# A change to a kernel

A Trainium2 kernel in raw Bass. Each change is traced through the code before it is run; then its result is given, and at the end why.

## The inputs

From the reference program:

~~~python
kernel_name = 'mk_conv_seq_d4_conv_nchw1024_r4_b827c9'
~~~

The reference program's inputs, by name, type and shape:

~~~text
x: float32 [1, 256, 32, 32]
L0_conv_mask: float32 [1, 4, 8, 8]
L0_conv_w1: float32 [64, 64, 1, 1]
L0_conv_w2: float32 [64, 16, 3, 3]
L0_conv_w3: float32 [256, 16, 1, 1]
L1_conv_w1: float32 [64, 256, 1, 1]
L1_conv_gn1_scale: float32 [64]
L1_conv_gn1_bias: float32 [64]
L1_conv_w_off: float32 [27, 64, 3, 3]
L1_conv_b_off: float32 [27]
L1_conv_w2: float32 [64, 64, 3, 3]
L1_conv_gn2_scale: float32 [64]
L1_conv_gn2_bias: float32 [64]
L1_conv_w3: float32 [256, 64, 1, 1]
L1_conv_gn3_scale: float32 [256]
L1_conv_gn3_bias: float32 [256]
L2_conv_w1: float32 [64, 256, 1, 1]
L2_conv_b1: float32 [64]
L2_conv_w_off: float32 [18, 64, 3, 3]
L2_conv_b_off: float32 [18]
L2_conv_w2: float32 [64, 64, 3, 3]
L2_conv_b2: float32 [64]
L2_conv_w3: float32 [256, 64, 1, 1]
L2_conv_b3: float32 [256]
L3_conv_theta_w: float32 [16, 256]
L3_conv_theta_b: float32 [16]
L3_conv_phi_w: float32 [16, 256]
L3_conv_phi_b: float32 [16]
L3_conv_g_w: float32 [16, 256]
L3_conv_g_b: float32 [16]
L3_conv_w_w: float32 [256, 16]
L3_conv_w_b: float32 [256]
L3_conv_bn_gamma: float32 [256]
L3_conv_bn_beta: float32 [256]
~~~

## The kernel

This version passes the check below. Parts that the changes do not touch are left out, as marked.

~~~python
from contextlib import ExitStack
import concourse.bass as bass
from concourse import mybir
F32 = mybir.dt.float32
F32R = mybir.dt.float32r
I32 = mybir.dt.int32
ALU = mybir.AluOpType
ACT = mybir.ActivationFunctionType
P = 128
C = 256
CT = C // P
H = W = 32
N = H * W
HALF = N // 2
TILES = N // P
ROWS = P // W
HID = 64
TAPS = 9
TAPSETS = 6
DENSE = 2
GTAPS = TAPS - DENSE
PAIRS = GTAPS // 2
CHUNKS = DENSE * TILES
STEP = CHUNKS // TILES
SRING = 3
CORNERS = 4
PATCH = CORNERS * HID
PW = W + 2
GROUPS0 = 4
G0 = HID // GROUPS0
D = 16
EPS = 1e-5
MAGIC = 1.5 * 2.0 ** 23
SLOT = 32
RUN = N // P
RING = 5
TPAD = H
FIRST = [("w1c", CT * G0), ("w1m", CT * GROUPS0), ("mask", 64), ("w2c", TAPSETS * G0),
         ("w2m", GROUPS0), ("w3c", HID), ("w3m", GROUPS0), ("ident", P)]
SECOND = [("g2", P), ("g8", P), ("base", 3 * TILES * TAPS), ("dbase", 3 * CHUNKS), ("sel", 3 * DENSE),
# ... lines 41 to 45 left out
          ("bns", CT), ("bnb", CT)]
B_C1 = 0
B_OM = 2
B_W4 = 3
B_OFF = 4
B_ST = 4
B_D = 6
B_C3 = 4
def width(fields):
    return sum(n for _, n in fields)
def conv_chain(nc, x_in, first_in, second_in, wb_in, grid_in, out):
    with ExitStack() as ctx:
        def sb(name, shape, dt=F32):
            return ctx.enter_context(nc.sbuf_tensor(name, shape, dt))
        def sem(name):
            return ctx.enter_context(nc.semaphore(name))
        x0 = sb("x0", [P, CT, N])
        x1 = sb("x1", [P, CT, N])
        x2 = sb("x2", [P, CT, N])
# ... lines 65 to 68 left out
        fld = {}
# ... lines 70 to 74 left out
        ident = fld["ident"]
# ... lines 76 to 84 left out
        om_sb = sb("om_sb", [2 * SLOT + 2, N])
# ... lines 86 to 88 left out
        bias_pos = [sb(f"bias_pos{b}", [P, 3, TILES, TAPS]) for b in range(2)]
        pos = sb("pos", [P, 3, TILES * TAPS])
        low = sb("low", [P, 2, TILES * TAPS])
        row_y = sb("row_y", [P, TILES * TAPS])
# ... lines 93 to 97 left out
        idx = [sb(f"idx{b}", [P, TILES * TAPS], I32) for b in range(2)]
        G = sb("G", [P, RING, GTAPS, PATCH])
        GW = sb("GW", [P, CORNERS, GTAPS, HID])
        GA = sb("GA", [P, 2, 2, GTAPS, HID])
        dbias = [sb(f"dbias{b}", [P, 3, DENSE, TILES]) for b in range(2)]
        sel = sb("sel", [2 * SLOT + 2, DENSE, 3, P])
        V = sb("V", [P, TILES, DENSE, HID])
# ... lines 105 to 107 left out
        pos_y = sb("pos_y", [P, DENSE, N])
        near_y = sb("near_y", [P, 2, N])
        hat_y = sb("hat_y", [P, 2, N])
        S = sb("S", [P, SRING, N])
        sT = sb("sT", [P, 2, PAIRS + 1, P])
# ... lines 113 to 118 left out
        nb = sb("nb", [P, CT])
# ... lines 120 to 125 left out
        ps = ctx.enter_context(nc.psum_tensor("ps", [P, 8, 512], F32))
        table = [nc.dram_tensor(f"table{b}", (TPAD + N, PATCH), F32, kind="Internal").ap()
# ... lines 128 to 138 left out
        s_lo = [sem(f"s_lo{b}") for b in range(3)]
        s_bpos = sem("s_bpos")
        s_offw = sem("s_offw")
        s_omA, s_omD = sem("s_omA"), sem("s_omD")
        s_omc = sem("s_omc")
        s_c2 = [sem(f"s_c2_{b}") for b in range(3)]
        s_hid = [sem(f"s_hid{b}") for b in range(3)]
        s_c3 = [sem(f"s_c3_{b}") for b in range(3)]
        s_t = [sem(f"s_t{b}") for b in range(3)]
        s_xa = [sem(f"s_xa{b}") for b in range(3)]
        s_xd = [sem(f"s_xd{b}") for b in range(3)]
# ... lines 150 to 155 left out
        s_om = sem("s_om")
        s_ftA, s_ftD = sem("s_ftA"), sem("s_ftD")
        s_tab = [sem(f"s_tab{b}") for b in range(2)]
        s_pos, s_idx, s_dist, s_abs = sem("s_pos"), sem("s_idx"), sem("s_dist"), sem("s_abs")
        s_hat, s_sig, s_w4 = sem("s_hat"), sem("s_sig"), sem("s_w4")
        s_gather = [[sem(f"s_gather{b}_{t}") for t in range(TILES)] for b in range(2)]
        s_gw = sem("s_gw")
        s_ga = sem("s_ga")
        s_grid = sem("s_grid")
# ... lines 165 to 167 left out
        s_free = [sem(f"s_free{h}") for h in range(2)]
        s_nx = sem("s_nx")
        s_hx = sem("s_hx")
        s_hxm = sem("s_hxm")
        s_ny = sem("s_ny")
        s_hy = sem("s_hy")
        s_S = sem("s_S")
        s_dense = sem("s_dense")
        s_st = sem("s_st")
        s_sT = sem("s_sT")
# ... lines 178 to 182 left out
        def half(ap, h):
            return ap[:, h * HALF:(h + 1) * HALF]
# ... lines 185 to 188 left out
        def half_rows(h):
            return slice(1 + h * H // 2, 1 + (h + 1) * H // 2)
        def as_rows(ap):
            return ap.rearrange("p (y x) -> p y x", x=W)
        def quarter(m, h):
            return ps[:, B_C3 + 2 * m + h, :]
        QUARTERS = [(h, m) for h in range(2) for m in range(CT)]
        def job(b, tap=None, axis=0):
            first = b * (1 + 3 * DENSE)
            return first if tap is None else first + 1 + tap * (3 - b) + axis
        def table_view(tab, row, side):
            return tab[row:row + N, side * P:(side + 1) * P].rearrange("(p j) e -> p j e", j=RUN)
        def table_source():
            ap = feat_t[:, 0:RUN, :]
            return bass.AP(ap.tensor, ap.offset, [list(ap.ap[0]), [HID, RUN], [1, 2 * HID]])
        @block.sync
        def _(sp):
            sp.dma_start(first[:], first_in).then_inc(s_first, 16)
            sp.dma_start(x0[:, 1, :], x_in[1]).then_inc(s_x[1], 16)
            sp.dma_start(second[:], second_in).then_inc(s_second, 16)
            sp.dma_start(at_w[D:D + 1, :], wb_in).then_inc(s_wb, 16)
            sp.dma_start(om_sb[2 * SLOT:, :], grid_in).then_inc(s_grid, 16)
            sp.wait_ge(s_zero, 1)
            for b in range(2):
                sp.dma_start(table[b][0:TPAD, 0:P], zeros[:]).then_inc(s_tab[b], 16)
                sp.dma_start(table[b][N:N + TPAD, P:PATCH], zeros[:]).then_inc(s_tab[b], 16)
            for b in range(2):
                sp.wait_ge(s_ftA, b + 1)
                sp.wait_ge(s_ftD, b + 1)
                sp.dma_start(table_view(table[b], TPAD, 0), table_source()).then_inc(s_tab[b], 16)
            for q, (h, m) in enumerate(QUARTERS):
                if q % 2 == 0:
                    sp.wait_ge(s_yo, q + 1)
                    sp.dma_start(half(out[m], h), half(yo[:, m, :], h)).then_inc(s_out, 16)
            sp.wait_ge(s_out, 16 * len(QUARTERS))
        @block.gpsimd
        def _(pool):
            pool.memset(zeros[:], 0.0).then_inc(s_zero, 1)
            pool.memset(pad[:], 0.0).then_inc(s_const, 1)
            pool.memset(split[:].bitcast(F32), 0.0).then_inc(s_const, 1)
            for b in range(2):
                pool.memset(offw[b][:].bitcast(F32), 0.0).then_inc(s_const, 1)
            pool.memset(feat[:, N:], 0.0).then_inc(s_const, 1)
            pool.memset(half_neg[:], -0.5).then_inc(s_const, 1)
            pool.memset(th[:], 1.0).then_inc(s_const, 1)
            pool.wait_ge(s_first, 16)
            m8 = fld["mask"].rearrange("p (y x) -> p y x", x=8)
            pool.tensor_copy(mask_x[:].rearrange("p y (x r) -> p (y x) r", r=4),
                             fld["mask"][:, :, None].to_broadcast([P, 64, 4])).then_inc(s_mask, 1)
            pool.wait_ge(s_mask, 1)
            pool.tensor_copy(mask[:].rearrange("p (y r x) -> p y r x", r=4, x=W),
                             mask_x[:, :, None, :].to_broadcast([P, 8, 4, W])).then_inc(s_mask, 1)
            def power(norm, p, m):
                pool.wait_ge(s_var, norm)
                pool.tensor_tensor(rstd[0:p, 0:m], var[0:p, 0:m], half_neg[0:p, 0:m],
                                   ALU.pow).then_inc(s_pow, 1)
            def gathers(b):
                pool.wait_ge(s_idx, b + 1)
                pool.wait_ge(s_tab[b], 64)
                for t in range(TILES):
                    done = b * TILES + t
                    if done >= RING:
                        pool.wait_ge(s_gw, done - RING + 1)
                    for k in range(GTAPS):
                        n = t * TAPS + k
                        pool.indirect_dma_start(
                            out=G[:, done % RING, k, :], out_offset=None, in_=table[b],
                            in_offset=bass.IndirectOffsetOnAxis(ap=idx[b][:, n:n + 1], axis=0),
                        ).then_inc(s_gather[b][t], 16)
            power(1, HID, 1)
            gathers(0)
            power(2, HID, 1)
            power(3, P, CT)
            gathers(1)
            power(4, P, CT)
        @block.vector
        def _(dve):
            steps = [0]
            def then(ins):
                steps[0] += 1
                ins.then_inc(s_d, 1)
                dve.wait_ge(s_d, steps[0])
# ... lines 271 to 348 left out
            def split_image(b):
                for h in range(2):
# ... lines 351 to 353 left out
                    hi = split[0:HID, rows, 1:1 + W]
                    dve.tensor_copy(hi, src).then_inc(s_hi[b], 1)
                    dve.wait_ge(s_hi[b], h + 1)
                    dve.tensor_tensor(split[HID:P, rows, 1:1 + W], src, hi.bitcast(F32),
                                      ALU.subtract).then_inc(s_lo[b], 1)
            def sampling(b):
                axes = 3 - b
                dve.wait_ge(s_tr, b + 1)
                dve.tensor_copy(feat_t[:, RUN, :], ps[:, B_C1 + 1, 0:HID]).then_inc(s_ftD, 1)
                dve.wait_ge(s_omc, 2 * b + 2)
                dve.tensor_copy(half(om_sb[0:2 * SLOT], 1), ps[0:2 * SLOT, B_OFF + 1, :]).then_inc(s_omD, 1)
                dve.wait_ge(s_om, b + 1)
                if b:
                    dve.wait_ge(s_w4, 1)
                if not b:
                    dve.wait_ge(s_bpos, 5)
                om = ps[:, B_OM, :].rearrange("p (t s o) -> p t s o", s=2, o=SLOT)
                out_pos = pos[:, 0:axes].rearrange("p a (t k) -> p t a k", k=TAPS)
                for part, other in enumerate((bias_pos[b][:, 0:axes].rearrange("p a t k -> p t a k"),
                                              out_pos)):
                    dve.tensor_tensor(
                        out_pos, om[:, :, part, 0:axes * TAPS].rearrange("p t (a k) -> p t a k", k=TAPS),
                        other, ALU.add).then_inc(s_pos, 1)
                    dve.wait_ge(s_pos, 2 * b + part + 1)
                then(dve.tensor_scalar(low[:], pos[:, 0:2], -0.5, 0.0, ALU.add, ALU.max))
                then(dve.tensor_scalar(low[:], low[:], MAGIC, MAGIC + W - 2, ALU.add, ALU.min))
                then(dve.tensor_scalar(row_y[:], low[:, 1], MAGIC - TPAD // W, float(W), ALU.subtract, ALU.mult))
                dve.scalar_tensor_tensor(out=idx[b][:], in0=low[:, 0], scalar=MAGIC, in1=row_y[:],
                                         op0=ALU.subtract, op1=ALU.add).then_inc(s_idx, 1)
                dve.scalar_tensor_tensor(out=dist[:], in0=low[:], scalar=MAGIC, in1=pos[:, 0:2],
                                         op0=ALU.subtract, op1=ALU.subtract).then_inc(s_dist, 1)
                dve.wait_ge(s_hat, b + 1)
                hy = hat[:, :, 1, :]
                if b == 0:
                    dve.wait_ge(s_sig, 1)
                    then(dve.tensor_tensor(hat_m[:], hat[:, :, 1, :],
                                           sig[:, None, :].to_broadcast([P, 2, TILES * TAPS]), ALU.mult))
                    hy = hat_m[:]
                w4 = ps[:, B_W4, 0:TILES * TAPS * CORNERS].rearrange("p (n y x) -> p n y x", x=2, y=2)
                hx = hat[:, :, 0, :]
                dve.tensor_tensor(
                    w4, hx.rearrange("p r n -> p n r")[:, :, None, :].to_broadcast([P, TILES * TAPS, 2, 2]),
                    hy.rearrange("p r n -> p n r")[:, :, :, None].to_broadcast([P, TILES * TAPS, 2, 2]),
                    ALU.mult).then_inc(s_w4, 1)
                dve.wait_ge(s_w4, b + 1)
            def operand(dst, b, *which):
                for h in range(2):
                    dve.wait_ge(s_full[h], job(b, *which) + 1)
                    dve.tensor_copy(dst[h], ps[:, B_D + h, :]).then_inc(s_free[h], 1)
            def dense_tap(b, i):
                done = b * DENSE + i
                operand([half(pos_y[:, i], h) for h in range(2)], b, i, 1)
                dve.wait_ge(s_hx, done + 1)
                if b == 0:
                    for h in range(2):
                        dve.wait_ge(s_free[h], job(b, i, 2) + 1)
                    dve.tensor_tensor(hat_x[:, i], hat_x[:, i], mod_x[:], ALU.mult).then_inc(s_hxm, 1)
                    dve.wait_ge(s_hxm, i + 1)
            def weigh(b):
                Vf = V[:].rearrange("p t d e -> p (t d e)")
                operand([half(Vf, h) for h in range(2)], b)
                dense_tap(b, 0)
                for t in range(TILES):
                    done = b * TILES + t
                    if t == 2:
                        dense_tap(b, 1)
                    for c in range(STEP * t, STEP * (t + 1)):
                        cd = b * CHUNKS + c
                        dve.wait_ge(s_hy, cd + 1)
                        if cd >= SRING:
                            dve.wait_ge(s_dense, cd - SRING + 1)
                        dve.tensor_tensor(S[:, c % SRING], hat_y[:, c % 2], hat_x[:, c // TILES],
                                          ALU.mult).then_inc(s_S, 1)
                    dve.wait_ge(s_gather[b][t], 16 * GTAPS)
                    if done:
                        dve.wait_ge(s_ga, done)
                    w = ps[:, B_W4, t * TAPS * CORNERS:(t * TAPS + GTAPS) * CORNERS]
                    dve.tensor_tensor(
                        GW[:].rearrange("p c k e -> p k c e"),
                        G[:, done % RING].rearrange("p k (c e) -> p k c e", e=HID),
                        w.rearrange("p (k c) -> p k c", c=CORNERS)[:, :, :, None]
                        .to_broadcast([P, GTAPS, CORNERS, HID]), ALU.mult).then_inc(s_gw, 1)
                    dve.wait_ge(s_gw, done + 1)
                    if done >= 2:
                        dve.wait_ge(s_st, done - 1)
                    dve.tensor_tensor(GA[:, t % 2], GW[:, 0:2], GW[:, 2:4], ALU.add).then_inc(s_ga, 1)
            for h in range(2):
                dve.wait_ge(s_c1[1], h + 1)
                then(dve.bn_stats(st[0:HID, 0, h, :], ps[0:HID, B_C1 + h, :]))
# ... lines 443 to 489 left out
        def _(act):
# ... lines 491 to 495 left out
            def features(b, scale, bias):
                for h in range(2):
                    act.activation(half(feat, h), ps[0:HID, B_C1 + h, :], ACT.Relu,
                                   scale=scale, bias=bias).then_inc(s_pad[b], 1)
            def sampling(b):
                act.wait_ge(s_tr, b + 1)
                act.activation(feat_t[:, 0:RUN, :], ps[:, B_C1, :].rearrange("p (j e) -> p j e", e=HID),
                               ACT.Copy).then_inc(s_ftA, 1)
                act.wait_ge(s_ftA, b + 1)
                act.wait_ge(s_ftD, b + 1)
                act.dma_start(table_view(table[b], 0, 1), table_source()).then_inc(s_tab[b], 16)
                act.wait_ge(s_omc, 2 * b + 1)
                act.activation(half(om_sb[0:2 * SLOT], 0), ps[0:2 * SLOT, B_OFF, :], ACT.Copy).then_inc(s_omA, 1)
                if b == 0:
                    act.wait_ge(s_pos, 2)
                    act.activation(sig[:], pos[:, 2], ACT.Sigmoid).then_inc(s_sig, 1)
                act.wait_ge(s_dist, b + 1)
                for r in range(2):
                    act.activation(absd[:, r], dist[:], ACT.Abs, bias=float(r)).then_inc(s_abs, 1)
                act.wait_ge(s_abs, 2 * b + 2)
                act.activation(hat[:], absd[:], ACT.Relu, scale=-1.0, bias=1.0).then_inc(s_hat, 1)
            def dense_tap(b, i):
                done = b * DENSE + i
                if b:
                    act.wait_ge(s_S, (i + 1) * TILES)
                if done:
                    act.wait_ge(s_hx, done)
                for h in range(2):
                    act.wait_ge(s_full[h], job(b, i, 0) + 1)
                    act.activation(half(near_x, h), ps[:, B_D + h, :], ACT.Abs,
                                   bias=dbias[b][:, 0, i, 0:1]).then_inc(s_free[h], 1)
                act.wait_ge(s_free[0], job(b, i, 0) + 1)
                act.wait_ge(s_free[1], job(b, i, 0) + 1)
                act.activation(hat_x[:, i], near_x[:], ACT.Relu, scale=-1.0, bias=1.0).then_inc(s_hx, 1)
                if b == 0:
                    if i:
                        act.wait_ge(s_hxm, i)
                    for h in range(2):
                        act.wait_ge(s_full[h], job(b, i, 2) + 1)
                        act.activation(half(mod_x, h), ps[:, B_D + h, :], ACT.Sigmoid,
                                       bias=dbias[b][:, 2, i, 0:1]).then_inc(s_free[h], 1)
            def chunks(b, t):
                todo = range(STEP * t, STEP * (t + 1))
                for c in todo:
                    if b * CHUNKS + c >= 2:
                        act.wait_ge(s_hy, b * CHUNKS + c - 1)
                    act.activation(near_y[:, c % 2], pos_y[:, c // TILES], ACT.Abs,
                                   bias=dbias[b][:, 1, c // TILES, c % TILES:c % TILES + 1]).then_inc(s_ny, 1)
                for c in todo:
                    cd = b * CHUNKS + c
                    act.wait_ge(s_ny, cd + 1)
                    if cd >= 2:
                        act.wait_ge(s_S, cd - 1)
                    act.activation(hat_y[:, c % 2], near_y[:, c % 2], ACT.Relu,
                                   scale=-1.0, bias=1.0).then_inc(s_hy, 1)
            def samples(b):
                act.wait_ge(s_dbias, 2)
                dense_tap(b, 0)
                for h in range(2):
                    act.wait_ge(s_free[h], job(b, 0, 1) + 1)
                chunks(b, 0)
                for t in range(TILES):
                    done = b * TILES + t
                    if t == 2:
                        dense_tap(b, 1)
                        for h in range(2):
                            act.wait_ge(s_free[h], job(b, 1, 1) + 1)
                    if t + 1 < TILES:
                        chunks(b, t + 1)
                    act.wait_ge(s_st, done + 1)
                    act.activation(sT[:, t % 2], ps[:, B_ST + t % 2, :]
                                   .rearrange("p (q n) -> p q n", n=P), ACT.Copy).then_inc(s_sT, 1)
            act.wait_ge(s_sb, 1)
            features(1, sc[0:HID, 0:1], nb[0:HID, 0:1])
            sampling(0)
            samples(0)
            act.wait_ge(s_sb, 2)
            for h in range(2):
                act.activation(half(hid[1], h), ps[0:HID, B_C1 + h, :], ACT.Relu,
                               scale=sc[0:HID, 0:1], bias=nb[0:HID, 0:1]).then_inc(s_hid[1], 1)
            for q, (h, m) in enumerate(QUARTERS):
                act.wait_ge(s_t[1], q + 1)
                act.activation(half(x2[:, m, :], h), half(x2[:, m, :], h), ACT.Relu,
                               bias=nb[:, m:m + 1]).then_inc(s_xa[1], 1)
            act.wait_ge(s_c1[2], 2)
            features(2, 1.0, fld["b2b1"][0:HID])
            sampling(1)
            samples(1)
            for h in range(2):
                act.wait_ge(s_c2[2], h + 1)
                act.activation(half(hid[2], h), ps[0:HID, B_C1 + h, :], ACT.Relu,
                               bias=fld["b2b2"][0:HID]).then_inc(s_hid[2], 1)
            for q, (h, m) in enumerate(QUARTERS):
                if not m:
# ... lines 590 to 597 left out
            for q, (h, m) in enumerate(QUARTERS):
                act.activation(half(yo[:, m, :], h), quarter(m, h), ACT.Identity,
                               scale=sc[:, m:m + 1], bias=nb[:, m:m + 1]).then_inc(s_fin, 1)
                if q % 2:
                    act.wait_ge(s_yo, q + 1)
                    act.dma_start(half(out[m], h), half(yo[:, m, :], h)).then_inc(s_out, 16)
        @block.tensor
        def _(pe):
            def conv1(b, weights, src):
                m = weights.shape[2]
                for h in range(2):
                    for t in range(CT):
                        mm = pe.matmul(ps[0:m, B_C1 + h, :], weights[:, t, :], half(src[:, t, :], h),
                                       start=(t == 0), stop=(t == CT - 1))
                    mm.then_inc(s_c1[b], 1)
            def tapsets():
                return [(P, 0, kx) for kx in range(3)] + [(HID, 2, kx) for kx in range(3)]
            def residual(src):
                for h, m in QUARTERS:
                    pe.matmul(quarter(m, h), ident, half(src[:, m, :], h), start=True, stop=False)
            def conv3(b, weights, start):
                for h in range(2):
                    pe.wait_ge(s_hid[b], h + 1)
                    for m in range(CT):
                        pe.matmul(quarter(m, h), weights[:, m * P:(m + 1) * P], half(hid[b], h),
                                  start=start, stop=True).then_inc(s_c3[b], 1)
            def group_stats(norm, p, m, matrix):
                pe.wait_ge(s_mv, norm)
                pe.matmul(ps[0:p, B_OM, 0:2 * m], matrix[0:p, 0:p],
                          mv[0:p, 0:m, :].rearrange("p m s -> p (m s)"),
                          start=True, stop=True).then_inc(s_gm, 1)
            def features(b):
                pe.wait_ge(s_pad[b + 1], 2)
                for j in range(RUN + 1):
                    tr = pe.transpose(ps[:, B_C1 + j // RUN, (j % RUN) * HID:(j % RUN + 1) * HID],
                                      feat[:, j:j + (P - 1) * RUN + 1:RUN], ident[0:HID, 0:HID])
                tr.then_inc(s_tr, 1)
                pe.wait_ge(s_offw, b + 1)
                pe.wait_ge(s_lo[b + 1], 2)
                for h in range(2):
                    for k in range(TAPS):
                        r = h * H // 2 + k // 3
                        om = pe.matmul(ps[:, B_OFF + h, :],
                                       offw[b][:, k].rearrange("p s o -> p (s o)"),
                                       split[:, r:r + H // 2, k % 3:k % 3 + W],
                                       start=(k == 0), stop=(k == TAPS - 1))
                    om.then_inc(s_omc, 1)
                for t in range(TILES):
                    if t == 0:
                        pe.wait_ge(s_omA, b + 1)
                    if t == TILES // 2:
                        pe.wait_ge(s_omD, b + 1)
                    om = pe.transpose(ps[:, B_OM, t * 2 * SLOT:(t + 1) * 2 * SLOT],
                                      om_sb[0:2 * SLOT, t * P:(t + 1) * P], ident[0:2 * SLOT, 0:2 * SLOT])
                om.then_inc(s_om, 1)
            def deform(b, weights, dense_weights):
                w = weights.rearrange("p (q o) -> p q o", o=HID)
                def bank(h, n):
                    if n:
                        pe.wait_ge(s_free[h], n)
                    return ps[:, B_D + h, :]
                for h in range(2):
                    dst = bank(h, job(b))
                    for t in range(4):
                        mm = pe.matmul(dst[:, t * P:(t + 1) * P],
                                       feat[:, (4 * h + t) * P:(4 * h + t + 1) * P],
                                       dense_weights[0:HID, :], start=True, stop=True)
                    mm.then_inc(s_full[h], 1)
                def positions(i):
                    for axis in range(3 - b):
                        for h in range(2):
                            pe.matmul(bank(h, job(b, i, axis)), sel[:, i, axis, :], half(om_sb, h),
                                      start=True, stop=True).then_inc(s_full[h], 1)
                def dense(c):
                    pe.wait_ge(s_S, b * CHUNKS + c + 1)
                    for h in range(2):
                        mm = pe.matmul(ps[0:HID, B_C1 + h, :], V[:, c % TILES, c // TILES, :],
                                       half(S[:, c % SRING], h), start=(c == 0),
                                       stop=(c == CHUNKS - 1 and h == 0))
                    mm.then_inc(s_dense, 1)
                def contract(t):
                    pe.wait_ge(s_sT, b * TILES + t + 1)
                    for q in range(PAIRS + 1):
                        mm = pe.matmul(ps[0:HID, B_C1 + t // 4, t % 4 * P:(t % 4 + 1) * P], w[:, q, :],
                                       sT[:, t % 2, q], start=False, stop=(t == TILES - 1 and q == PAIRS))
                    if t >= TILES - 2:
                        mm.then_inc(s_c2[b + 1], 1)
                if b == 0:
                    pe.wait_ge(s_grid, 16)
                    pe.wait_ge(s_sel, 1)
                positions(0)
                for t in range(TILES):
                    done = b * TILES + t
                    if t == 2:
                        positions(1)
                    for c in range(STEP * t, STEP * (t + 1)):
                        dense(c)
                    pe.wait_ge(s_ga, done + 1)
                    if done >= 2:
                        pe.wait_ge(s_sT, done - 1)
                    for q in range(PAIRS + 1):
                        k = min(2 * q, GTAPS - 2)
                        for c in range(2):
                            mm = pe.matmul(ps[:, B_ST + t % 2, q * P:(q + 1) * P],
                                           GA[:, t % 2, c, k:k + 2, :].rearrange("p k e -> p (k e)"),
                                           ident, is_transpose=True, start=(c == 0), stop=(c == 1))
                    mm.then_inc(s_st, 1)
                    if t:
                        contract(t - 1)
                contract(TILES - 1)
            pe.wait_ge(s_wbd, 4)
            for t in range(CT):
                pe.wait_ge(s_x[t], 16)
            conv1(0, w1bd[:].rearrange("p t d g o -> p t (d g o)"), x0)
            residual(x0)
            pe.wait_ge(s_pad[0], 4)
            for h in range(2):
                for e, (p, r, kx) in enumerate(tapsets()):
                    r0 = r + h * H // 2
                    mm = pe.matmul(ps[0:HID, B_OM + h, :], w2bd[0:p, e].rearrange("p g o -> p (g o)"),
                                   pad[0:p, r0:r0 + H // 2, kx:kx + W],
                                   start=(e == 0), stop=(e == TAPSETS - 1))
                mm.then_inc(s_c2[0], 1)
            conv3(0, w3bd[:].rearrange("p g o -> p (g o)"), False)
            pe.wait_ge(s_xa[0], 2)
            pe.wait_ge(s_xd[0], 2)
            pe.wait_ge(s_second, 16)
            conv1(1, fld["b1w1"].rearrange("p (t o) -> p t o", o=HID), x1)
            group_stats(1, HID, 1, fld["g2"])
            features(0)
            deform(0, fld["b1w2"], fld["b1wd"])
            group_stats(2, HID, 1, fld["g2"])
            conv3(1, fld["b1w3"][0:HID], True)
            group_stats(3, P, CT, fld["g8"])
            pe.wait_ge(s_xa[1], 4)
            conv1(2, fld["b2w1"].rearrange("p (t o) -> p t o", o=HID), x2)
            features(1)
            deform(1, fld["b2w2"], fld["b2wd"])
            residual(x2)
            conv3(2, fld["b2w3"][0:HID], False)
            pgw = fld["pgw"].rearrange("p (t e) -> p t e", e=2 * D)
            thw = fld["thw"].rearrange("p (t e) -> p t e", e=D)
            for h in range(2):
                pe.wait_ge(s_xa[2], h + 1)
                pe.wait_ge(s_xd[2], h + 1)
                for t in range(h * TILES // 2, (h + 1) * TILES // 2):
                    for i in range(CT):
# ... lines 745 to 803 left out
def lay_out(i):
    import numpy as np
    def col(v):
        return v.reshape(-1, P).T
    def twice(v):
        return np.concatenate([v, v]).reshape(P, 1)
    def tapsets(w):
        top = w[:, :, 0, :].transpose(1, 2, 0)
        mid = w[:, :, 1, :].transpose(1, 2, 0)
        low = w[:, :, 2, :].transpose(1, 2, 0)
        return np.concatenate([np.concatenate([top, low], 1), np.concatenate([mid, np.zeros_like(low)], 1)], 0)
    def taps(w):
        return np.tile(w.reshape(w.shape[0], HID, TAPS).transpose(1, 2, 0), (2, 1, 1))
    def channels(w):
        return w.reshape(w.shape[0], CT, P).transpose(2, 1, 0)
    def dense(w):
        return w.reshape(HID, HID, TAPS)[:, :, GTAPS:].transpose(1, 2, 0)
    def pairs(w):
        w = w.reshape(HID, HID, TAPS).transpose(2, 1, 0)[:GTAPS]
        w = np.concatenate([w[:-1], np.zeros_like(w[:1]), w[-1:]], 0)
        return w.reshape(PAIRS + 1, P, HID).transpose(1, 0, 2)
    def rows(v):
        return np.broadcast_to(v.reshape(1, -1), (P, v.size))
# ... lines 827 to 833 left out
    parts.update({
        "w1c": w1, "mask": np.tile(np.repeat(m, G0, 0), (2, 1)), "w2c": w2, "w3c": w3,
        "b1w1": channels(i["L1_conv_w1"].reshape(HID, C)), "b1off": taps(i["L1_conv_w_off"]),
# ... lines 837 to 842 left out
        "b2w1": channels(i["L2_conv_w1"].reshape(HID, C)), "b2off": taps(i["L2_conv_w_off"][xy]),
# ... lines 844 to 854 left out
def kernel(**inputs):
# ... lines 856 to 861 left out
    args = [nc.dram_tensor(k, a.shape, mybir.dt.from_np(a.dtype), kind="ExternalInput").ap()
            for k, a in arrays.items()]
    out = nc.dram_tensor("out", (CT, P, N), F32, kind="ExternalOutput").ap()
# ... lines 865 to 868 left out
~~~

## The check

Each version is built for the chip and then run in the instruction-level simulator with its race detector on. The run must end, and the outputs must be finite and agree with the reference within bounds. A version can fail by a data race, a semaphore race, a deadlock, NaN or inf, wrong values, a read of memory that it has not written, or a refusal by the build. The simulator fills memory that was never written with NaN and refuses most reads of bytes that still belong to an earlier tile. The race detector takes semaphore waits and drains, with what follows from them, as order. Queue order serves between TensorE's matmuls and transposes, except in the row-tile case below; on another engine it does not order a compute instruction's write after an earlier compute instruction's read, whatever the distance. It also counts as data races, when nothing orders them, two engines on one PSUM bank and 32-partition quadrant, reads included; two matmuls from different row tiles of one tiling mode into one bank and quadrant; and two Pool instructions in which different Q7 cores both read or both write the same 16 partitions, the cores being counted from each operand's start partition. A wait on an engine's compute instruction covers its earlier compute instructions. Most reads of SBUF or PSUM bytes last written under another tensor's name are refused, padding included.

## Change 1, to the kernel above

~~~diff
--- before.py
+++ after.py
@@ -21,7 +21,11 @@
 GTAPS = TAPS - DENSE
 PAIRS = GTAPS // 2
 CHUNKS = DENSE * TILES
-STEP = CHUNKS // TILES
+BESIDE = [0, 1, 3, 3, 3, 3, 3, 0]
+FIRST_CHUNK = [sum(BESIDE[:t]) for t in range(TILES + 1)]
+DENSE_AT = [0, 3]
+PARTS = [(0, 4), (4, GTAPS)]
+UNITS = len(PARTS) * TILES
 SRING = 3
 CORNERS = 4
 PATCH = CORNERS * HID
@@ -46,9 +50,9 @@
           ("bns", CT), ("bnb", CT)]
 B_C1 = 0
 B_OM = 2
+B_ST = [4, 2]
 B_W4 = 3
 B_OFF = 4
-B_ST = 4
 B_D = 6
 B_C3 = 4
 def width(fields):
@@ -139,7 +143,7 @@
         s_lo = [sem(f"s_lo{b}") for b in range(3)]
         s_bpos = sem("s_bpos")
         s_offw = sem("s_offw")
-        s_omA, s_omD = sem("s_omA"), sem("s_omD")
+        s_omA = sem("s_omA")
         s_omc = sem("s_omc")
         s_c2 = [sem(f"s_c2_{b}") for b in range(3)]
         s_hid = [sem(f"s_hid{b}") for b in range(3)]
@@ -158,7 +162,8 @@
         s_tab = [sem(f"s_tab{b}") for b in range(2)]
         s_pos, s_idx, s_dist, s_abs = sem("s_pos"), sem("s_idx"), sem("s_dist"), sem("s_abs")
         s_hat, s_sig, s_w4 = sem("s_hat"), sem("s_sig"), sem("s_w4")
-        s_gather = [[sem(f"s_gather{b}_{t}") for t in range(TILES)] for b in range(2)]
+        s_gather = [[[sem(f"s_gather{b}_{t}_{part}") for part in range(len(PARTS))]
+                     for t in range(TILES)] for b in range(2)]
         s_gw = sem("s_gw")
         s_ga = sem("s_ga")
         s_grid = sem("s_grid")
@@ -243,18 +248,19 @@
                 pool.tensor_tensor(rstd[0:p, 0:m], var[0:p, 0:m], half_neg[0:p, 0:m],
                                    ALU.pow).then_inc(s_pow, 1)
             def gathers(b):
-                pool.wait_ge(s_idx, b + 1)
                 pool.wait_ge(s_tab[b], 64)
                 for t in range(TILES):
                     done = b * TILES + t
+                    if t % (TILES // 2) == 0:
+                        pool.wait_ge(s_idx, 2 * b + t // (TILES // 2) + 1)
                     if done >= RING:
-                        pool.wait_ge(s_gw, done - RING + 1)
+                        pool.wait_ge(s_gw, len(PARTS) * (done - RING + 1))
                     for k in range(GTAPS):
                         n = t * TAPS + k
                         pool.indirect_dma_start(
                             out=G[:, done % RING, k, :], out_offset=None, in_=table[b],
                             in_offset=bass.IndirectOffsetOnAxis(ap=idx[b][:, n:n + 1], axis=0),
-                        ).then_inc(s_gather[b][t], 16)
+                        ).then_inc(s_gather[b][t][int(k >= PARTS[1][0])], 16)
             power(1, HID, 1)
             gathers(0)
             power(2, HID, 1)
@@ -360,26 +366,32 @@
                 axes = 3 - b
                 dve.wait_ge(s_tr, b + 1)
                 dve.tensor_copy(feat_t[:, RUN, :], ps[:, B_C1 + 1, 0:HID]).then_inc(s_ftD, 1)
-                dve.wait_ge(s_omc, 2 * b + 2)
-                dve.tensor_copy(half(om_sb[0:2 * SLOT], 1), ps[0:2 * SLOT, B_OFF + 1, :]).then_inc(s_omD, 1)
-                dve.wait_ge(s_om, b + 1)
                 if b:
                     dve.wait_ge(s_w4, 1)
                 if not b:
                     dve.wait_ge(s_bpos, 5)
-                om = ps[:, B_OM, :].rearrange("p (t s o) -> p t s o", s=2, o=SLOT)
-                out_pos = pos[:, 0:axes].rearrange("p a (t k) -> p t a k", k=TAPS)
-                for part, other in enumerate((bias_pos[b][:, 0:axes].rearrange("p a t k -> p t a k"),
-                                              out_pos)):
-                    dve.tensor_tensor(
-                        out_pos, om[:, :, part, 0:axes * TAPS].rearrange("p t (a k) -> p t a k", k=TAPS),
-                        other, ALU.add).then_inc(s_pos, 1)
-                    dve.wait_ge(s_pos, 2 * b + part + 1)
-                then(dve.tensor_scalar(low[:], pos[:, 0:2], -0.5, 0.0, ALU.add, ALU.max))
-                then(dve.tensor_scalar(low[:], low[:], MAGIC, MAGIC + W - 2, ALU.add, ALU.min))
-                then(dve.tensor_scalar(row_y[:], low[:, 1], MAGIC - TPAD // W, float(W), ALU.subtract, ALU.mult))
-                dve.scalar_tensor_tensor(out=idx[b][:], in0=low[:, 0], scalar=MAGIC, in1=row_y[:],
-                                         op0=ALU.subtract, op1=ALU.add).then_inc(s_idx, 1)
+                for h in range(2):
+                    om = (ps[:, B_OM + h, 0:TILES * SLOT]
+                          .rearrange("p (t s o) -> p t s o", s=2, o=SLOT))
+                    tiles = slice(h * TILES // 2, (h + 1) * TILES // 2)
+                    n = slice(h * TILES // 2 * TAPS, (h + 1) * TILES // 2 * TAPS)
+                    dve.wait_ge(s_om, 2 * b + h + 1)
+                    out_pos = pos[:, 0:axes, n].rearrange("p a (t k) -> p t a k", k=TAPS)
+                    for part, other in enumerate((bias_pos[b][:, 0:axes, tiles]
+                                                  .rearrange("p a t k -> p t a k"), out_pos)):
+                        dve.tensor_tensor(
+                            out_pos,
+                            om[:, :, part, 0:axes * TAPS].rearrange("p t (a k) -> p t a k", k=TAPS),
+                            other, ALU.add).then_inc(s_pos, 1)
+                        dve.wait_ge(s_pos, 4 * b + 2 * h + part + 1)
+                    then(dve.tensor_scalar(low[:, :, n], pos[:, 0:2, n], -0.5, 0.0, ALU.add, ALU.max))
+                    then(dve.tensor_scalar(low[:, :, n], low[:, :, n], MAGIC, MAGIC + W - 2,
+                                           ALU.add, ALU.min))
+                    then(dve.tensor_scalar(row_y[:, n], low[:, 1, n], MAGIC - TPAD // W, float(W),
+                                           ALU.subtract, ALU.mult))
+                    dve.scalar_tensor_tensor(out=idx[b][:, n], in0=low[:, 0, n], scalar=MAGIC,
+                                             in1=row_y[:, n], op0=ALU.subtract,
+                                             op1=ALU.add).then_inc(s_idx, 1)
                 dve.scalar_tensor_tensor(out=dist[:], in0=low[:], scalar=MAGIC, in1=pos[:, 0:2],
                                          op0=ALU.subtract, op1=ALU.subtract).then_inc(s_dist, 1)
                 dve.wait_ge(s_hat, b + 1)
@@ -400,10 +412,8 @@
                 for h in range(2):
                     dve.wait_ge(s_full[h], job(b, *which) + 1)
                     dve.tensor_copy(dst[h], ps[:, B_D + h, :]).then_inc(s_free[h], 1)
-            def dense_tap(b, i):
-                done = b * DENSE + i
-                operand([half(pos_y[:, i], h) for h in range(2)], b, i, 1)
-                dve.wait_ge(s_hx, done + 1)
+            def weights_x(b, i):
+                dve.wait_ge(s_hx, b * DENSE + i + 1)
                 if b == 0:
                     for h in range(2):
                         dve.wait_ge(s_free[h], job(b, i, 2) + 1)
@@ -412,31 +422,36 @@
             def weigh(b):
                 Vf = V[:].rearrange("p t d e -> p (t d e)")
                 operand([half(Vf, h) for h in range(2)], b)
-                dense_tap(b, 0)
                 for t in range(TILES):
                     done = b * TILES + t
-                    if t == 2:
-                        dense_tap(b, 1)
-                    for c in range(STEP * t, STEP * (t + 1)):
+                    if t - 1 in DENSE_AT:
+                        weights_x(b, DENSE_AT.index(t - 1))
+                    for c in range(FIRST_CHUNK[t], FIRST_CHUNK[t + 1]):
                         cd = b * CHUNKS + c
                         dve.wait_ge(s_hy, cd + 1)
                         if cd >= SRING:
                             dve.wait_ge(s_dense, cd - SRING + 1)
                         dve.tensor_tensor(S[:, c % SRING], hat_y[:, c % 2], hat_x[:, c // TILES],
                                           ALU.mult).then_inc(s_S, 1)
-                    dve.wait_ge(s_gather[b][t], 16 * GTAPS)
-                    if done:
-                        dve.wait_ge(s_ga, done)
-                    w = ps[:, B_W4, t * TAPS * CORNERS:(t * TAPS + GTAPS) * CORNERS]
-                    dve.tensor_tensor(
-                        GW[:].rearrange("p c k e -> p k c e"),
-                        G[:, done % RING].rearrange("p k (c e) -> p k c e", e=HID),
-                        w.rearrange("p (k c) -> p k c", c=CORNERS)[:, :, :, None]
-                        .to_broadcast([P, GTAPS, CORNERS, HID]), ALU.mult).then_inc(s_gw, 1)
-                    dve.wait_ge(s_gw, done + 1)
-                    if done >= 2:
-                        dve.wait_ge(s_st, done - 1)
-                    dve.tensor_tensor(GA[:, t % 2], GW[:, 0:2], GW[:, 2:4], ALU.add).then_inc(s_ga, 1)
+                    if t in DENSE_AT:
+                        i = DENSE_AT.index(t)
+                        operand([half(pos_y[:, i], h) for h in range(2)], b, i, 1)
+                    for part, (k0, k1) in enumerate(PARTS):
+                        u = len(PARTS) * done + part
+                        w = ps[:, B_W4, (t * TAPS + k0) * CORNERS:(t * TAPS + k1) * CORNERS]
+                        dve.wait_ge(s_gather[b][t][part], 16 * (k1 - k0))
+                        if u >= 2:
+                            dve.wait_ge(s_ga, u - 1)
+                        dve.tensor_tensor(
+                            GW[:, :, k0:k1].rearrange("p c k e -> p k c e"),
+                            G[:, done % RING, k0:k1].rearrange("p k (c e) -> p k c e", e=HID),
+                            w.rearrange("p (k c) -> p k c", c=CORNERS)[:, :, :, None]
+                            .to_broadcast([P, k1 - k0, CORNERS, HID]), ALU.mult).then_inc(s_gw, 1)
+                        dve.wait_ge(s_gw, u + 1)
+                        if u >= 4:
+                            dve.wait_ge(s_st, u - 3)
+                        dve.tensor_tensor(GA[:, t % 2, :, k0:k1], GW[:, 0:2, k0:k1], GW[:, 2:4, k0:k1],
+                                          ALU.add).then_inc(s_ga, 1)
             for h in range(2):
                 dve.wait_ge(s_c1[1], h + 1)
                 then(dve.bn_stats(st[0:HID, 0, h, :], ps[0:HID, B_C1 + h, :]))
@@ -504,10 +519,12 @@
                 act.wait_ge(s_ftA, b + 1)
                 act.wait_ge(s_ftD, b + 1)
                 act.dma_start(table_view(table[b], 0, 1), table_source()).then_inc(s_tab[b], 16)
-                act.wait_ge(s_omc, 2 * b + 1)
-                act.activation(half(om_sb[0:2 * SLOT], 0), ps[0:2 * SLOT, B_OFF, :], ACT.Copy).then_inc(s_omA, 1)
+                for h in range(2):
+                    act.wait_ge(s_omc, 2 * b + h + 1)
+                    act.activation(half(om_sb[0:2 * SLOT], h), ps[0:2 * SLOT, B_OFF + h, :],
+                                   ACT.Copy).then_inc(s_omA, 1)
                 if b == 0:
-                    act.wait_ge(s_pos, 2)
+                    act.wait_ge(s_pos, 4)
                     act.activation(sig[:], pos[:, 2], ACT.Sigmoid).then_inc(s_sig, 1)
                 act.wait_ge(s_dist, b + 1)
                 for r in range(2):
@@ -534,37 +551,33 @@
                         act.wait_ge(s_full[h], job(b, i, 2) + 1)
                         act.activation(half(mod_x, h), ps[:, B_D + h, :], ACT.Sigmoid,
                                        bias=dbias[b][:, 2, i, 0:1]).then_inc(s_free[h], 1)
-            def chunks(b, t):
-                todo = range(STEP * t, STEP * (t + 1))
-                for c in todo:
-                    if b * CHUNKS + c >= 2:
-                        act.wait_ge(s_hy, b * CHUNKS + c - 1)
-                    act.activation(near_y[:, c % 2], pos_y[:, c // TILES], ACT.Abs,
-                                   bias=dbias[b][:, 1, c // TILES, c % TILES:c % TILES + 1]).then_inc(s_ny, 1)
-                for c in todo:
-                    cd = b * CHUNKS + c
-                    act.wait_ge(s_ny, cd + 1)
-                    if cd >= 2:
-                        act.wait_ge(s_S, cd - 1)
-                    act.activation(hat_y[:, c % 2], near_y[:, c % 2], ACT.Relu,
-                                   scale=-1.0, bias=1.0).then_inc(s_hy, 1)
+            def chunk(b, c):
+                cd = b * CHUNKS + c
+                if c % TILES == 0:
+                    for h in range(2):
+                        act.wait_ge(s_free[h], job(b, c // TILES, 1) + 1)
+                if cd >= 2:
+                    act.wait_ge(s_hy, cd - 1)
+                    act.wait_ge(s_S, cd - 1)
+                act.activation(near_y[:, c % 2], pos_y[:, c // TILES], ACT.Abs,
+                               bias=dbias[b][:, 1, c // TILES, c % TILES:c % TILES + 1]).then_inc(s_ny, 1)
+                act.wait_ge(s_ny, cd + 1)
+                act.activation(hat_y[:, c % 2], near_y[:, c % 2], ACT.Relu,
+                               scale=-1.0, bias=1.0).then_inc(s_hy, 1)
             def samples(b):
                 act.wait_ge(s_dbias, 2)
-                dense_tap(b, 0)
-                for h in range(2):
-                    act.wait_ge(s_free[h], job(b, 0, 1) + 1)
-                chunks(b, 0)
                 for t in range(TILES):
-                    done = b * TILES + t
-                    if t == 2:
-                        dense_tap(b, 1)
-                        for h in range(2):
-                            act.wait_ge(s_free[h], job(b, 1, 1) + 1)
-                    if t + 1 < TILES:
-                        chunks(b, t + 1)
-                    act.wait_ge(s_st, done + 1)
-                    act.activation(sT[:, t % 2], ps[:, B_ST + t % 2, :]
-                                   .rearrange("p (q n) -> p q n", n=P), ACT.Copy).then_inc(s_sT, 1)
+                    for c in range(FIRST_CHUNK[t], FIRST_CHUNK[t + 1]):
+                        chunk(b, c)
+                    if t in DENSE_AT:
+                        dense_tap(b, DENSE_AT.index(t))
+                    for part, (k0, k1) in enumerate(PARTS):
+                        unit = slice(part * 2, part * 2 + 2)
+                        u = len(PARTS) * (b * TILES + t) + part
+                        act.wait_ge(s_st, u + 1)
+                        act.activation(sT[:, t % 2, unit],
+                                       ps[:, B_ST[part], 0:2 * P]
+                                       .rearrange("p (q n) -> p q n", n=P), ACT.Copy).then_inc(s_sT, 1)
             act.wait_ge(s_sb, 1)
             features(1, sc[0:HID, 0:1], nb[0:HID, 0:1])
             sampling(0)
@@ -576,7 +589,7 @@
             for q, (h, m) in enumerate(QUARTERS):
                 act.wait_ge(s_t[1], q + 1)
                 act.activation(half(x2[:, m, :], h), half(x2[:, m, :], h), ACT.Relu,
-                               bias=nb[:, m:m + 1]).then_inc(s_xa[1], 1)
+                               bias=nb[:, m:m + 1]).then_inc(s_xd[1] if m else s_xa[1], 1)
             act.wait_ge(s_c1[2], 2)
             features(2, 1.0, fld["b2b1"][0:HID])
             sampling(1)
@@ -603,17 +616,19 @@
                     act.dma_start(half(out[m], h), half(yo[:, m, :], h)).then_inc(s_out, 16)
         @block.tensor
         def _(pe):
-            def conv1(b, weights, src):
+            def conv1(b, weights, src, ready=()):
                 m = weights.shape[2]
                 for h in range(2):
+                    for halves in ready:
+                        pe.wait_ge(halves, h + 1)
                     for t in range(CT):
                         mm = pe.matmul(ps[0:m, B_C1 + h, :], weights[:, t, :], half(src[:, t, :], h),
                                        start=(t == 0), stop=(t == CT - 1))
                     mm.then_inc(s_c1[b], 1)
             def tapsets():
                 return [(P, 0, kx) for kx in range(3)] + [(HID, 2, kx) for kx in range(3)]
-            def residual(src):
-                for h, m in QUARTERS:
+            def residual(src, quarters):
+                for h, m in quarters:
                     pe.matmul(quarter(m, h), ident, half(src[:, m, :], h), start=True, stop=False)
             def conv3(b, weights, start):
                 for h in range(2):
@@ -634,6 +649,13 @@
                 tr.then_inc(s_tr, 1)
                 pe.wait_ge(s_offw, b + 1)
                 pe.wait_ge(s_lo[b + 1], 2)
+                def to_pixels(h):
+                    pe.wait_ge(s_omA, 2 * b + h + 1)
+                    for t in range(TILES // 2):
+                        om = pe.transpose(ps[:, B_OM + h, t * 2 * SLOT:(t + 1) * 2 * SLOT],
+                                          half(om_sb[0:2 * SLOT], h)[:, t * P:(t + 1) * P],
+                                          ident[0:2 * SLOT, 0:2 * SLOT])
+                    om.then_inc(s_om, 1)
                 for h in range(2):
                     for k in range(TAPS):
                         r = h * H // 2 + k // 3
@@ -641,15 +663,10 @@
                                        offw[b][:, k].rearrange("p s o -> p (s o)"),
                                        split[:, r:r + H // 2, k % 3:k % 3 + W],
                                        start=(k == 0), stop=(k == TAPS - 1))
+                        if h and k == 3:
+                            to_pixels(0)
                     om.then_inc(s_omc, 1)
-                for t in range(TILES):
-                    if t == 0:
-                        pe.wait_ge(s_omA, b + 1)
-                    if t == TILES // 2:
-                        pe.wait_ge(s_omD, b + 1)
-                    om = pe.transpose(ps[:, B_OM, t * 2 * SLOT:(t + 1) * 2 * SLOT],
-                                      om_sb[0:2 * SLOT, t * P:(t + 1) * P], ident[0:2 * SLOT, 0:2 * SLOT])
-                om.then_inc(s_om, 1)
+                to_pixels(1)
             def deform(b, weights, dense_weights):
                 w = weights.rearrange("p (q o) -> p q o", o=HID)
                 def bank(h, n):
@@ -675,41 +692,50 @@
                                        half(S[:, c % SRING], h), start=(c == 0),
                                        stop=(c == CHUNKS - 1 and h == 0))
                     mm.then_inc(s_dense, 1)
-                def contract(t):
-                    pe.wait_ge(s_sT, b * TILES + t + 1)
-                    for q in range(PAIRS + 1):
+                def pairs(u):
+                    return range(u % 2 * 2, u % 2 * 2 + 2)
+                def contract(u):
+                    t = u // len(PARTS)
+                    pe.wait_ge(s_sT, b * UNITS + u + 1)
+                    for q in pairs(u):
                         mm = pe.matmul(ps[0:HID, B_C1 + t // 4, t % 4 * P:(t % 4 + 1) * P], w[:, q, :],
-                                       sT[:, t % 2, q], start=False, stop=(t == TILES - 1 and q == PAIRS))
-                    if t >= TILES - 2:
-                        mm.then_inc(s_c2[b + 1], 1)
+                                       sT[:, t % 2, q], start=False, stop=(u == UNITS - 1 and q == PAIRS))
+                    if u == UNITS - 1:
+                        mm.then_inc(s_c2[b + 1], 2)
                 if b == 0:
                     pe.wait_ge(s_grid, 16)
                     pe.wait_ge(s_sel, 1)
-                positions(0)
                 for t in range(TILES):
-                    done = b * TILES + t
-                    if t == 2:
-                        positions(1)
-                    for c in range(STEP * t, STEP * (t + 1)):
+                    for c in range(FIRST_CHUNK[t], FIRST_CHUNK[t + 1]):
                         dense(c)
-                    pe.wait_ge(s_ga, done + 1)
-                    if done >= 2:
-                        pe.wait_ge(s_sT, done - 1)
-                    for q in range(PAIRS + 1):
-                        k = min(2 * q, GTAPS - 2)
-                        for c in range(2):
-                            mm = pe.matmul(ps[:, B_ST + t % 2, q * P:(q + 1) * P],
-                                           GA[:, t % 2, c, k:k + 2, :].rearrange("p k e -> p (k e)"),
-                                           ident, is_transpose=True, start=(c == 0), stop=(c == 1))
-                    mm.then_inc(s_st, 1)
-                    if t:
-                        contract(t - 1)
-                contract(TILES - 1)
+                    if t in DENSE_AT:
+                        positions(DENSE_AT.index(t))
+                    if t == TILES - 1 and b:
+                        residual(x2, QUARTERS[1:])
+                    for u in range(len(PARTS) * t, len(PARTS) * (t + 1)):
+                        done = b * UNITS + u
+                        if u >= 2:
+                            contract(u - 2)
+                        if u == UNITS - 1:
+                            contract(u - 1)
+                            if b:
+                                residual(x2, QUARTERS[:1])
+                        pe.wait_ge(s_ga, done + 1)
+                        if done >= 2:
+                            pe.wait_ge(s_sT, done - 1)
+                        for q in pairs(u):
+                            k = min(2 * q, GTAPS - 2)
+                            for c in range(2):
+                                mm = pe.matmul(ps[:, B_ST[u % 2], q % 2 * P:(q % 2 + 1) * P],
+                                               GA[:, t % 2, c, k:k + 2, :].rearrange("p k e -> p (k e)"),
+                                               ident, is_transpose=True, start=(c == 0), stop=(c == 1))
+                        mm.then_inc(s_st, 1)
+                contract(UNITS - 1)
             pe.wait_ge(s_wbd, 4)
             for t in range(CT):
                 pe.wait_ge(s_x[t], 16)
             conv1(0, w1bd[:].rearrange("p t d g o -> p t (d g o)"), x0)
-            residual(x0)
+            residual(x0, QUARTERS)
             pe.wait_ge(s_pad[0], 4)
             for h in range(2):
                 for e, (p, r, kx) in enumerate(tapsets()):
@@ -719,21 +745,17 @@
                                    start=(e == 0), stop=(e == TAPSETS - 1))
                 mm.then_inc(s_c2[0], 1)
             conv3(0, w3bd[:].rearrange("p g o -> p (g o)"), False)
-            pe.wait_ge(s_xa[0], 2)
-            pe.wait_ge(s_xd[0], 2)
             pe.wait_ge(s_second, 16)
-            conv1(1, fld["b1w1"].rearrange("p (t o) -> p t o", o=HID), x1)
+            conv1(1, fld["b1w1"].rearrange("p (t o) -> p t o", o=HID), x1, (s_xa[0], s_xd[0]))
             group_stats(1, HID, 1, fld["g2"])
             features(0)
             deform(0, fld["b1w2"], fld["b1wd"])
             group_stats(2, HID, 1, fld["g2"])
             conv3(1, fld["b1w3"][0:HID], True)
             group_stats(3, P, CT, fld["g8"])
-            pe.wait_ge(s_xa[1], 4)
-            conv1(2, fld["b2w1"].rearrange("p (t o) -> p t o", o=HID), x2)
+            conv1(2, fld["b2w1"].rearrange("p (t o) -> p t o", o=HID), x2, (s_xa[1], s_xd[1]))
             features(1)
             deform(1, fld["b2w2"], fld["b2wd"])
-            residual(x2)
             conv3(2, fld["b2w3"][0:HID], False)
             pgw = fld["pgw"].rearrange("p (t e) -> p t e", e=2 * D)
             thw = fld["thw"].rearrange("p (t e) -> p t e", e=D)
~~~

### Trace

**Step 1. The hunks in order.**
- Constants: `BESIDE`, `FIRST_CHUNK`, `DENSE_AT`, `PARTS`, `UNITS` replace `STEP`. `B_ST` becomes banks `[4, 2]`.
- Semaphores: `s_omD` goes, and `s_gather` gets one semaphore per part.
- Pool gathers: `s_idx` by half, `s_gw` by two units per tile.
- DVE sampling: two halves over `pos`, `low`, `row_y`, `idx`, from banks 2 and 3.
- DVE weigh: `weights_x` split off; GW and GA by part.
- ACT: both `om_sb` copies, `chunk`, `samples` by unit; `s_xd[1]` for m=1.
- PE: `conv1` waits by half, `to_pixels`, `residual(src, quarters)`, `contract(u)`, `s_c2` raised by 2.

**Step 2. Chunk table.** The sum of `BESIDE` is 16, equal to `CHUNKS`. `FIRST_CHUNK` is 0,0,1,4,7,10,13,16,16. So t=0 has none, t=1 has chunk 0, t=2 has 1–3, t=4 has 7–9, t=6 has 13–15, t=7 none. Chunk 8 is the first of tap 1 and falls at t=4, after the tap is prepared at t=3.

**Step 3. Offsets.** Is bank 2 or 3 touched by two engines at once? `to_pixels(0)` waits `s_omA >= 2b+1`, runs inside the h=1 sum at k=3 and writes bank 2, while that sum is in bank 5. The inner `om` is local to the function, so `om.then_inc(s_omc, 1)` still marks the k=8 matmul. DVE waits `s_om >= 2b+h+1`, so it reads bank 2 while PE may write bank 3, and bank 3 only after the second group. Each half has 4*64 = 256 columns = `TILES*SLOT`; the view is [P,4,27], matching `out_pos` [P,4,3,9].

DVE later writes `w4` into bank 3. Its own earlier reads there are covered by `dve.wait_ge(s_pos, 4 * b + 2 * h + part + 1)`, last value 4 for b=0 and 8 for b=1. ACT's `sig` waits 4, all of b=0.

For b=1, bank 3's old `w4` reads precede GA increments that PE has waited on. Bank 2's last unit was read before `contract(15)`, and the group statistics there feed x2, which conv1(2) waits for.

**Step 4. Halves of low and idx.** The halves n=0:36 and 36:72 do not overlap, and `then` waits after each step. `dist` reads the whole of `low` and of `pos[:, 0:2]` after both. Pool waits `s_idx` 2b+1 at t=0 and 2b+2 at t=4; tiles 0–3 use columns below 36. DVE's second write of `idx` meets no gather read.

**Step 5. om_sb.** ACT now fills both halves. For b=1 the overwrite follows `s_omc`, an increment PE makes after all of b=0's reads. PE's `positions` follows both `s_omA` waits. DVE no longer writes it, so losing `s_omD` leaves no wait in the printed code.

**Step 6. Units on DVE.** Part 0 waits 64 = 4*16, part 1 waits 48 = 3*16, each on its own semaphore, as Pool sends k 0–3 and 4–6. At u=2 the GW write waits `s_ga >= 1`, the read of unit 0. At u=4 GA waits `s_st >= 1`, the transpose of unit 0 in the same slot. At u=31 it waits 28, unit 27. GA reads GW after `s_gw >= u+1`. For done=5 Pool waits `s_gw >= 2`, both parts of tile 0; for done=15 it waits 22, both parts of tile 10.

**Step 7. Units on PE and ACT.** Does a transpose take a tap outside its part? Odd u takes q=2 (taps 4,5) and q=3 (k=5, taps 5,6); even u takes taps 0–3. All are inside. u=0 uses bank 4, u=1 bank 2; u=2 waits `s_sT >= 1`, ACT's read of unit 0. ACT writes `sT[:, t%2, unit]` for u=4 after `s_st >= 5`; PE issued `contract(0)` at u=2, ahead of that transpose, and the Trainium skill's PSUM page has matmuls complete in program order. At u=15 contracts 13 and 14 precede, and 15 comes after the loop.

**Step 8. Accumulation.** Could a contract precede the start of its sum? dense(0) at t=1 has `start=(c == 0)` over all 512 columns of both banks; contract(0) comes after it at u=2. The skill's PSUM page says a later matmul without the flag adds where bits are set, and dense(0) sets them. Bank 0's last contract is u=7 (issued at u=9), before dense(15) closes that bank.

**Step 9. Residual in advance.** At t=7, b=1, `QUARTERS[1:]` writes banks 6, 5, 7. Banks 6 and 7 held `B_D`. PE has waited for S of chunk 15, which follows DVE's `pos_y` copies and its wait on `s_hx >= 4`, hence ACT's reads. Bank 5 was last read for `om_sb`, before `s_omA`. Bank 4 is written only after `contract(14)`, which waits `s_sT >= 31`, the read of unit 14; unit 15 uses bank 2. Here the first flag clears only its own bank. No open sum is disturbed.

**Step 10. Deadlock.** t=0: PE job 1 needs V copied by DVE; ACT frees x, DVE's `operand` frees y, ACT frees the modulation. DVE does `operand` before its gather waits, and the gathers need only tables and indices. t=1: ACT has seen `s_st` 2, then makes chunk 0 after `s_free >= 3`; DVE's `weights_x(0)` waits `s_free >= 4`, which is reached at t=0. t=4: chunk 9 waits `s_dense >= 7`, from t=3. Chunk 3 waits `s_dense >= 1`, from t=1. No wait looks to a later tile. At t=3 job 6 needs job 5 freed by DVE's `operand`, which follows chunk 6 only; ACT's `s_hxm >= 1` came at t=1.

**Step 11. Hat buffers.** `chunk` waits `s_hy` and `s_S` at cd-1 before overwriting `near_y` and `hat_y`. For b=1 ACT waits `s_S >= 8` and `16` before refilling `hat_x`. Chunk 7 at t=4 reads tap 0 while tap 1 is multiplied elsewhere. `pos_y[:, 1]` is waited for at c=8 by `s_free` for job (b,1,1).

**Step 12. conv1 and s_c2.** For block 1, ACT raises `s_xa[1]` for m=0 and `s_xd[1]` for m=1, in h order; waits of h+1 on both cover each half, and after h=1 all four. Block 0's increments and any other user of `s_xd[1]` are in lines left out. The `s_c2` increment of 2 meets waits of 1 and 2 after the last contract. The skill's overview says compute semaphores go by 1; whether a 2 is refused is not shown, and the `then_inc` argument takes a value.

**Step 13. Weighing.** No fault is met in the printed lines. The riskiest new access is the early residual into bank 4, closed by `pe.wait_ge(s_sT, b * UNITS + u + 1)` in `contract(14)`. The remaining doubts are the increment by 2 and the unseen `s_xa`/`s_xd` users. The forecast is a pass.

Verdict before the run: it passes the check (chance of passing: 84 in 100).

### Result

The version passed the check.

## Why change 1 passed

A near version failed with a data race:

~~~text
PsumBankConflict: PSUM bank conflict (core 0): PE WRITE(ps) and the earlier DVE READ(ps) both use PSUM bank 2, partitions 0-31, and nothing orders them: the earlier instruction is DVE instruction #44 and engine PE is only synchronized with DVE instructions through #42.
Prior Instruction I-528 : DVE TensorTensor wait:S[s_pos]>=1 out=[dt.float32@pos_set:[[216, 128], [9, 4], [72, 3], [1, 9]]] in=[dt.float32@ps_set+1056:[[4096, 128], [64, 4], [1, 27]], dt.float32@pos_set:[[216, 128], [9, 4], [72, 3], [1, 9]]] op=AluOpType.add  update:S[s_pos]++1
[cut]
~~~

From that version to this one (the hunks that bear on the fault; 10 others are left out):

~~~diff
--- before.py
+++ after.py
@@ -369,6 +371,7 @@
                 if not b:
                     dve.wait_ge(s_bpos, 5)
-                om = ps[:, B_OM, :].rearrange("p (t s o) -> p t s o", s=2, o=SLOT)
-                for h in range(2):
+                for h in range(2):
+                    om = (ps[:, B_OM + h, 0:TILES * SLOT]
+                          .rearrange("p (t s o) -> p t s o", s=2, o=SLOT))
                     tiles = slice(h * TILES // 2, (h + 1) * TILES // 2)
                     n = slice(h * TILES // 2 * TAPS, (h + 1) * TILES // 2 * TAPS)
@@ -379,5 +382,5 @@
                         dve.tensor_tensor(
                             out_pos,
-                            om[:, tiles, part, 0:axes * TAPS].rearrange("p t (a k) -> p t a k", k=TAPS),
+                            om[:, :, part, 0:axes * TAPS].rearrange("p t (a k) -> p t a k", k=TAPS),
                             other, ALU.add).then_inc(s_pos, 1)
                         dve.wait_ge(s_pos, 4 * b + 2 * h + part + 1)
@@ -649,7 +652,7 @@
                 def to_pixels(h):
                     pe.wait_ge(s_omA, 2 * b + h + 1)
-                    for t in range(h * TILES // 2, (h + 1) * TILES // 2):
-                        om = pe.transpose(ps[:, B_OM, t * 2 * SLOT:(t + 1) * 2 * SLOT],
-                                          om_sb[0:2 * SLOT, t * P:(t + 1) * P],
+                    for t in range(TILES // 2):
+                        om = pe.transpose(ps[:, B_OM + h, t * 2 * SLOT:(t + 1) * 2 * SLOT],
+                                          half(om_sb[0:2 * SLOT], h)[:, t * P:(t + 1) * P],
                                           ident[0:2 * SLOT, 0:2 * SLOT])
                     om.then_inc(s_om, 1)
~~~

The riskiest point is `to_pixels(1)`. It waits only for `s_omA`, ACT's copy, and nothing makes PE wait for DVE's `tensor_tensor` additions on the first half. Those additions can still be reading while PE transposes the second half.

The passing version separates the two by bank: PE writes `ps[:, B_OM + h, ...]` and DVE reads `ps[:, B_OM + h, 0:TILES * SLOT]`, so h=0 is bank 2 and h=1 is bank 3. DVE reaches bank 3 only after `dve.wait_ge(s_om, 2 * b + h + 1)`.

The near version kept both halves in `ps[:, B_OM, ...]`, at disjoint columns. Its message names a DVE read at `ps_set+1056` with `wait:S[s_pos]>=1`. Offset 1056 is 2*512 + 32, so this is b=0, h=0, part 1, four tiles, in bank 2. PE is ordered only through DVE #42, and the read is #44. The PE write is not named; likely it is `to_pixels(1)`, since the unit transposes wait for the later `s_ga`.

Disjoint columns do not help. The message counts by bank and partitions 0-31, and the PSUM page says a TensorE write and a VectorE read on one bank and quadrant at once raise `PSUM_COLLISION`, so a chip could be harmed too if the two overlap in time (not run).

The trace in hindsight. The forecast was right. Step 3 decided it: it asked whether banks 2 and 3 meet two engines, and placed the halves in separate banks behind `s_om`. Step 13 ranks the early residual as riskiest, but the near version's run failed at bank 2.

One false statement: Step 10's "which follows chunk 6 only". On DVE's queue the t=3 `operand` follows chunks 4 to 6 and all the units of tiles 0 to 2, and it waits for `s_full`. None of these is later work, so the absence of deadlock stands. Step 10's "the gathers need only tables and indices" holds for the first five tiles only: from `done >= RING` on they also wait for `s_gw`, as Step 6 counts, and that too is earlier work.

The pass settles for the build and simulator the increment of 2 on `s_c2`, and that the unseen users of `s_xa` and `s_xd` fit. Step 12 rested on those left-out lines and said so.

To carry over. When a PSUM result is split into halves so that one engine may start early, check that the half still being written and the half being read lie in different banks or different 32-partition quadrants, or that the writer waits for the reader; disjoint columns of one bank and quadrant do not suffice.
